# A change to a kernel

A Trainium2 kernel in raw Bass. Each change is traced through the code before it is run; then its result is given, and at the end why.

## The inputs

The reference program's inputs, by name, type and shape:

~~~text
x: float32 [3125, 64]
src: int32 [100000]
dst: int32 [100000]
edge_type_100: int32 [100000]
L0_gnn_W1: float32 [64, 64]
L0_gnn_b1: float32 [64]
L0_gnn_g1: float32 [64]
L0_gnn_be1: float32 [64]
L0_gnn_rm1: float32 [64]
L0_gnn_rv1: float32 [64]
L0_gnn_W2: float32 [64, 64]
L0_gnn_b2: float32 [64]
L0_gnn_g2: float32 [64]
L0_gnn_be2: float32 [64]
L0_gnn_rm2: float32 [64]
L0_gnn_rv2: float32 [64]
L1_gnn_W1: float32 [128, 128]
L1_gnn_b1: float32 [128]
L1_gnn_W2: float32 [128, 64]
L1_gnn_b2: float32 [64]
L2_gnn_init_rel: float32 [100, 64]
L2_gnn_c1_w_in: float32 [64, 128]
L2_gnn_c1_w_out: float32 [64, 128]
L2_gnn_c1_w_loop: float32 [64, 128]
L2_gnn_c1_w_rel: float32 [64, 128]
L2_gnn_c1_loop_rel: float32 [1, 64]
L2_gnn_c1_bias: float32 [128]
L2_gnn_c1_gamma: float32 [128]
L2_gnn_c1_beta: float32 [128]
L2_gnn_c2_w_in: float32 [128, 64]
L2_gnn_c2_w_out: float32 [128, 64]
L2_gnn_c2_w_loop: float32 [128, 64]
L2_gnn_c2_w_rel: float32 [128, 64]
L2_gnn_c2_loop_rel: float32 [1, 128]
L2_gnn_c2_bias: float32 [64]
L2_gnn_c2_gamma: float32 [64]
L2_gnn_c2_beta: float32 [64]
L3_gnn_W: float32 [64, 64]
L3_gnn_b: float32 [64]
L3_gnn_gamma: float32 [64]
L3_gnn_beta: float32 [64]
~~~

## The kernel

This version passes the check below. Parts that the changes do not touch are left out, as marked.

~~~python
from contextlib import ExitStack
import numpy as np
import concourse.bass as bass
from concourse import mybir
F32 = mybir.dt.float32
BF16 = mybir.dt.bfloat16
I32 = mybir.dt.int32
I16 = mybir.dt.int16
ALU = mybir.AluOpType
ACT = mybir.ActivationFunctionType
AX = mybir.AxisListType
P = 128
NODES = 3125
BLOCKS = 25
LO = NODES // BLOCKS
D = 64
EDGES = 100000
HALF = EDGES // 2
HP = P // 2
COLS = -(-HALF // HP)
LAST = HALF - (HP - 1) * COLS
BUCKETS = 2 * BLOCKS
TILES = HALF // P + HALF // P + BUCKETS + 2
GROUP = 4
GROUPS = TILES // GROUP
SLOTS = TILES * P
BANK = 512
BANKS = -(-NODES // BANK)
RELS = 100
# ... lines 30 to 35 stand in the diff
assert TILES % GROUP == 0 and TILES % CH == 0 and STEPS * 2 * SCATTER == COLS
assert HALF // P * 2 + 1 + BUCKETS <= TILES
def dft(d):
    n = np.arange(d)[:, None] * np.arange(d // 2)[None, :] * (2 * np.pi / d)
# ... lines 40 to 68 left out
        self.sem = ctx.enter_context(nc.semaphore(name))
        self.base = 0
class Chain:
    def __init__(self, eng, signal):
        self.eng, self.of, self.n, self.turn = eng, signal, signal.base, 0
    def __call__(self, ins):
        self.n += 1
        ins.then_inc(self.of.sem, 1)
        self.eng.wait_ge(self.of.sem, self.n + self.turn)
# ... lines 78 to 80 left out
    def close(self):
        self.of.base = self.n
def gnn_stack(nc, a, out):
    ctx = ExitStack()
    with ctx:
        used = {}
        def sb(name, shape, dt, c=ctx):
            used[name] = used.get(name, 0) + 1
            if used[name] > 1:
                name = f"{name}_{used[name]}"
            return c.enter_context(nc.sbuf_tensor(name, shape, dt))
        def signal(name):
            return Signal(ctx, nc, name)
        psum = ctx.enter_context(nc.psum_tensor("psum", [P, 8 * BANK], F32))
        load = signal("load")
        store = signal("store")
        vec = signal("vec")
        act_step = signal("act_step")
        pe_step = signal("pe_step")
        pool_step = signal("pool_step")
        passed = signal("passed")
# ... lines 102 to 107 stand in the diff
        loop_d = {d: nc.dram_tensor(f"loop_term{d}", [LO, BLOCKS * d], F32, kind="Internal").ap()
                  for d in (64, 128)}
        cst = sb("cst", [P, 3 * P + 8 + BLOCKS], F32)
        ident, before = cst[:, 0:P], cst[:, P:2 * P]
        iota = cst[:, 2 * P:3 * P]
# ... lines 113 to 115 left out
        lo_s = sb("lo_s", [P, TILES + GROUP], F32)
        gidx_s = sb("gidx_s", [P, TILES + 2 * GROUP], I32)
        bucket_r = sb("bucket_r", [1, GROUP + TILES], I16)
        deg_half = sb("deg_half", [LO, BUCKETS], F32)
        deg_in = sb("deg_in", [LO, BLOCKS], F32)
        ones_f = sb("ones_f", [P, P], F32)
# ... lines 122 to 128 stand in the diff
        rel2 = sb("rel2", [RELS, 2 * D], F32)
        sort = ExitStack()
        with sort:
            src_i = sb("src_i", [P, COLS], I32, sort)
            dst_i = sb("dst_i", [P, COLS], I32, sort)
            typ_i = sb("typ_i", [P, COLS], I32, sort)
            src_f = sb("src_f", [P, COLS], F32, sort)
            key = sb("key", [P, COLS], F32, sort)
            tmp = sb("tmp", [P, COLS], F32, sort)
            run = sb("run", [P, COLS], F32, sort)
            rank = sb("rank", [P, COLS], F32, sort)
            mask = sb("mask", [P, COLS], F32, sort)
            rec = sb("rec", [P, COLS, 4], F32, sort)
            row_i = sb("row_i", [P, COLS], I32, sort)
            cnt = sb("cnt", [P, BLOCKS], F32, sort)
            tot = sb("tot", [P, BLOCKS, 2], F32, sort)
            tot_i = sb("tot_i", [P, BLOCKS, 2], I32, sort)
            nt = sb("nt", [P, BLOCKS, 2], F32, sort)
            incl = sb("incl", [P, BLOCKS, 2], F32, sort)
# ... lines 148 to 153 stand in the diff
            with nc.Block() as block:
# ... lines 155 to 167 stand in the diff
            with nc.Block() as block:
                @block.sync
                def _(sp):
                    sp.dma_start(cst[:], a["const_small"]).then_inc(load.sem, 16)
                    n = 1
                    for t, name in ((src_i, "src"), (dst_i, "dst"), (typ_i, "edge_type_100")):
                        for h in range(2):
                            at = a[name][h * HALF:(h + 1) * HALF]
                            full = at[0:(HP - 1) * COLS].rearrange("(p c) -> p c", c=COLS)
                            rest = at[(HP - 1) * COLS:HALF].rearrange("(p c) -> p c", p=1)
                            sp.dma_start(t[h * HP:h * HP + HP - 1, :], full).then_inc(load.sem, 16)
                            sp.dma_start(t[h * HP + HP - 1:h * HP + HP, 0:LAST], rest).then_inc(load.sem, 16)
                            n += 2
                    sp.dma_start(rec_d[0:SLOTS, :].rearrange("(p t) w -> p (t w)", p=P),
                                 empty[:].rearrange("p t w -> p (t w)")).then_inc(store.sem, 16)
                    sp.wait_ge(load.sem, load.base + 16 * n)
                    sp.wait_ge(store.sem, store.base + 16)
                    load.base += 16 * n
                    store.base += 16
            with nc.Block() as block:
                @block.vector
# ... lines 189 to 201 stand in the diff
                    link(v.tensor_scalar(run[:], tmp[:], 1.0, None, ALU.mult))
                    link(v.tensor_scalar(base[:, 0:1], in_half[1], float(NODES), None, ALU.mult))
                    link(v.tensor_scalar(rec[:, :, 1], run[:], base[:, 0:1], None, ALU.add))
# ... lines 205 to 216 left out
            with nc.Block() as block:
                @block.tensor
                def _(pe):
                    nc.tensor.matmul(psum[:, 0:BLOCKS], before, cnt[:], start=True, stop=True)
                    for h in range(2):
                        last = nc.tensor.matmul(psum[:, BANK * (h + 1):BANK * (h + 1) + BLOCKS],
                                                in_half[h].to_broadcast([P, P]), cnt[:],
                                                start=True, stop=True)
                    last.then_inc(pe_step.sem, 1)
                @block.vector
                def _(dve):
                    link = Chain(dve, vec)
                    v = nc.vector
                    dve.wait_ge(pe_step.sem, pe_step.base + 1)
# ... lines 231 to 236 left out
                    link(v.tensor_copy(nt[:], tot_i[:]))
                    link(v.tensor_scalar(nt[:], nt[:], 1.0, None, ALU.max))
                    flat = nt[:].rearrange("p k h -> p (k h)")
# ... lines 240 to 245 stand in the diff
                    link(v.tensor_scalar(base[:], incl[:, :, 0], in_half[0], float(P), ALU.mult, ALU.mult))
                    link(v.tensor_scalar(base2[:], incl[:, :, 1], in_half[1], float(P), ALU.mult, ALU.mult))
                    link(v.tensor_tensor(base[:], base[:], base2[:], ALU.add))
# ... lines 249 to 271 left out
            with nc.Block() as block:
                @block.vector
                def _(dve):
                    def stage(h, first):
# ... lines 276 to 287 stand in the diff
                        for h in range(2):
                            pool.wait_ge(st_made.sem, k * 4 + 2 * h + 2)
                            pool.sem_inc(passed.sem)
                            for c in range(SCATTER):
                                nc.gpsimd.indirect_dma_start(
                                    rec_d, bass.IndirectOffsetOnAxis(ap=st_row[h][:, c:c + 1], axis=0),
                                    st_rec[h][:, c, :], None).then_inc(st_sent[h].sem, 16)
# ... lines 295 to 308 stand in the diff
                    sp.dma_start(rec_s[:].rearrange("p t w -> p (t w)"),
                                 rec_d[0:SLOTS, :].rearrange("(p t) w -> p (t w)", p=P)).then_inc(load.sem, 16)
                    sp.wait_ge(load.sem, load.base + 16)
                    load.base += 16
            with nc.Block() as block:
                @block.vector
                def _(dve):
# ... lines 316 to 318 left out
                    link(v.memset(lo_s[:], -1.0))
                    link(v.tensor_copy(lo_s[:, 0:TILES], rec_s[:, :, 0]))
                    link(v.memset(gidx_s[:], 0))
# ... lines 322 to 428 stand in the diff
        projected, evacuated = signal("projected"), signal("evacuated")
        with nc.Block() as block:
            @block.vector
            def _(dve):
# ... lines 433 to 454 stand in the diff
            with nc.Block() as block:
                @block.vector
                def _(dve):
                    link = Chain(dve, vec)
                    v = nc.vector
                    link(v.tensor_copy(parts[:, :, 0:D], h))
                    link(v.tensor_tensor(rem[:], h, parts[:, :, 0:D], ALU.subtract))
                    link(v.tensor_copy(parts[:, :, D:2 * D], rem[:]))
                    link(v.tensor_tensor(parts[:, :, 2 * D:3 * D], rem[:], parts[:, :, D:2 * D], ALU.subtract))
                    link.close()
            with nc.Block() as block:
                @block.tensor
                def _(pe):
                    with pe.Fori(0, BLOCKS // BLOCKS5) as i:
                        pe.wait_ge(agg_out.sem, i * BLOCKS5 + agg_out.base)
                        for k in range(BLOCKS5):
                            for s in range(BLOCKS):
                                mm = nc.tensor.matmul(psum[0:LO, k * BANK:k * BANK + 3 * D],
# ... lines 473 to 475 left out
                            mm.then_inc(agg_done.sem, 1)
                @block.vector
                def _(dve):
                    with dve.Fori(0, BLOCKS // BLOCKS5) as i:
                        for k in range(BLOCKS5):
                            dve.wait_ge(agg_done.sem, i * BLOCKS5 + k + 1 + agg_done.base)
                            nc.vector.tensor_reduce(
                                res[:, bass.ds(i * BLOCKS5 + k, 1), :].rearrange("p a f -> p (a f)"),
                                psum[0:LO, k * BANK:k * BANK + 3 * D].rearrange("p (c f) -> p f c", c=3),
                                AX.X, ALU.add).then_inc(agg_out.sem, 1)
                    dve.wait_ge(agg_out.sem, agg_out.base + BLOCKS)
            agg_done.base += BLOCKS
            agg_out.base += BLOCKS
        def project(ins, K, ws, res, M):
            C = len(ins)
            with ExitStack() as c:
                stage = sb("stage", [LO, C, BLOCKS5, K], F32, c)
                turn = sb("turn", [K, BLOCKS5, C * LO], F32, c)
                with nc.Block() as block:
                    @block.scalar
                    def _(act):
                        with act.Fori(0, BLOCKS // BLOCKS5) as i:
                            act.wait_ge(turned.sem, i * BLOCKS5 + turned.base)
                            for n in range(C):
                                nc.scalar.copy(stage[:, n, :, :], ins[n][:, bass.ds(i * BLOCKS5, BLOCKS5), :]).then_inc(staged.sem, 1)
                            for k in range(BLOCKS5):
                                act.wait_ge(turned.sem, i * BLOCKS5 + k + 1 + turned.base)
                                act.wait_ge(projected.sem, i * BLOCKS5 + projected.base)
                                nc.scalar.copy(turn[:, k, :], psum[0:K, k * BANK:k * BANK + C * LO]).then_inc(copied.sem, 1)
                    @block.tensor
                    def _(pe):
                        with pe.Fori(0, BLOCKS // BLOCKS5) as i:
                            pe.wait_ge(staged.sem, i * C + C + staged.base)
                            pe.wait_ge(copied.sem, i * BLOCKS5 + copied.base)
                            pe.sem_inc(passed.sem)
                            for k in range(BLOCKS5):
                                for n in range(C):
                                    mm = nc.tensor.transpose(psum[0:K, k * BANK + n * LO:k * BANK + (n + 1) * LO],
                                                             stage[:, n, k, :], ident[0:LO, 0:LO])
                                mm.then_inc(turned.sem, 1)
                            pe.wait_ge(evacuated.sem, i + evacuated.base)
                            for k in range(BLOCKS5):
                                pe.wait_ge(copied.sem, i * BLOCKS5 + k + 1 + copied.base)
                                for n in range(C):
                                    mm = nc.tensor.matmul(psum[0:LO, 5 * BANK + k * P:5 * BANK + k * P + M],
# ... lines 521 to 524 left out
                    def _(dve):
                        with dve.Fori(0, BLOCKS // BLOCKS5) as i:
                            dve.wait_ge(projected.sem, i * BLOCKS5 + BLOCKS5 + projected.base)
                            nc.vector.tensor_copy(
                                res[:, bass.ds(i * BLOCKS5, BLOCKS5), :],
                                psum[0:LO, 5 * BANK:5 * BANK + BLOCKS5 * P].rearrange("p (k m) -> p k m", m=P)[:, :, 0:M],
                            ).then_inc(evacuated.sem, 1)
                        dve.wait_ge(evacuated.sem, evacuated.base + BLOCKS // BLOCKS5)
# ... lines 533 to 544 left out
                def _(dve):
                    link = Chain(dve, vec)
                    steps(nc.vector, link)
                    link.close()
# ... lines 549 to 551 left out
                def _(act):
                    link = Chain(act, act_step)
                    link(step())
                    link.close()
# ... lines 556 to 558 left out
                def _(sp):
                    for dst, src in pairs:
                        sp.dma_start(dst, src).then_inc(load.sem, 16)
                    sp.wait_ge(load.sem, load.base + 16 * len(pairs))
            load.base += 16 * len(pairs)
        def store_all(pairs):
            with nc.Block() as block:
                @block.sync
                def _(sp):
                    for dst, src in pairs:
                        sp.dma_start(dst, src).then_inc(store.sem, 16)
                    sp.wait_ge(store.sem, store.base + 16 * len(pairs))
# ... lines 571 to 593 left out
        def batch_norm(y, m, gamma, beta):
            with ExitStack() as c:
# ... lines 596 to 598 left out
                def total(src, finish):
                    vector_steps(lambda v, link: link(v.tensor_reduce(part_sum[:], src.rearrange("p b m -> p m b"), AX.X, ALU.add)))
                    with nc.Block() as block:
                        @block.tensor
                        def _(pe):
                            nc.tensor.matmul(psum[0:LO, 0:m], ones_f[0:LO, 0:LO], part_sum[:],
                                             start=True, stop=True).then_inc(pe_step.sem, 1)
                        @block.vector
                        def _(dve):
                            dve.wait_ge(pe_step.sem, pe_step.base + 1)
                            link = Chain(dve, vec)
                            finish(nc.vector, link)
                            link.close()
# ... lines 612 to 619 left out
                def scale(v, link):
                    link(v.tensor_tensor(stat[:], stat[:], gamma, ALU.mult))
                    link(v.tensor_tensor(y, y, over_nodes(stat[:], m), ALU.mult))
# ... lines 623 to 629 stand in the diff
            w = sb("l0_w", [D, 2, D], F32, c)
            load_all([(vs[:, i, :], row(f"L0_gnn_{n}", D)) for i, n in enumerate(vectors)]
                     + [(w[:, i, :], a[f"L0_gnn_W{i + 1}"]) for i in range(2)])
            at = {n: vs[:, i, :] for i, n in enumerate(vectors)}
# ... lines 634 to 692 left out
        RING = 4
# ... lines 694 to 699 left out
        def edge_pass(d, acc, rel_parts):
            W = 3 * d // 2
            RS = 2 * d
# ... lines 703 to 864 left out
                def _(pe):
                    for j, (to, lhs, rhs, turned_) in enumerate(jobs):
                        k, m = to.shape
                        where = psum[0:k, j * BANK:j * BANK + m]
                        mm = nc.tensor.transpose(where, lhs, rhs) if turned_ else \
                            nc.tensor.matmul(where, lhs, rhs, start=True, stop=True)
                        mm.then_inc(pe_step.sem, 1)
                @block.vector
                def _(dve):
                    link = Chain(dve, vec)
                    for j, (to, *_) in enumerate(jobs):
                        k, m = to.shape
                        dve.wait_ge(pe_step.sem, pe_step.base + j + 1)
                        link(nc.vector.tensor_copy(to, psum[0:k, j * BANK:j * BANK + m]))
                    link.close()
            pe_step.base += len(jobs)
        load_all([(rel[:], a["L2_gnn_init_rel"])])
        def comp_layer(c, n, d, m, feats, rel_in, res, rel_next):
            W = 3 * d // 2
# ... lines 884 to 1008 left out
~~~

## The check

Each version is built for the chip and then run in the instruction-level simulator with its race detector on. The run must end, and the outputs must be finite and agree with the reference within bounds. A version can fail by a data race, a semaphore race, a deadlock, NaN or inf, wrong values, a read of memory that it has not written, or a refusal by the build. The simulator fills memory that was never written with NaN and refuses most reads of bytes that still belong to an earlier tile.

## Change 1, to the kernel above

~~~diff
--- before.py
+++ after.py
@@ -30,6 +30,9 @@
 CH = 104
 NCH = TILES // CH
 EPS = 1e-5
+QUAD = 4
+VR = 3
+SHIFT = 8
 SCATTER = 23
 STEPS = COLS // (2 * SCATTER)
 BLOCKS5 = 5
@@ -102,6 +105,8 @@
         rec_d = nc.dram_tensor("sorted_edges", [SLOTS + P, 4], F32, kind="Internal").ap()
         typ_d = nc.dram_tensor("sorted_types", [TILES + 2 * GROUP, P], BF16, kind="Internal").ap()
         adj_d = nc.dram_tensor("adj_saved", [LO, BLOCKS * NODES], BF16, kind="Internal").ap()
+        quads_d = nc.dram_tensor("fours", [1, (TILES + QUAD) * 4], I16, kind="Internal").ap()
+        bank_d = nc.dram_tensor("tile_banks", [2, TILES], F32, kind="Internal").ap()
         x_d = nc.dram_tensor("x_saved", [LO, BLOCKS * D], F32, kind="Internal").ap()
         table_d = {d: nc.dram_tensor(f"gather_table{d}", [2 * NODES, d], F32, kind="Internal").ap()
                    for d in (64, 128)}
@@ -122,7 +127,9 @@
         one_col = cst[:, 3 * P + 3:3 * P + 4]
         ones_b = sb("ones_b", [P, 1], BF16)
         first_tile_i = sb("first_tile_i", [1, BUCKETS + 2], I32)
-        x = sb("x", [LO, BLOCKS, D], F32)
+        first_tile_f = sb("first_tile_f", [P, BLOCKS], F32)
+        x_room = sb("x", [P, max(BLOCKS * D, 2 * (TILES + QUAD))], F32)
+        x = x_room[0:LO, 0:BLOCKS * D].rearrange("p (s d) -> p s d", s=BLOCKS)
         dinv = sb("dinv", [LO, BLOCKS], F32)
         dinv_half = sb("dinv_half", [LO, BLOCKS, 2], F32)
         rel = sb("rel", [RELS, D], F32)
@@ -148,6 +155,14 @@
             base = sb("base", [P, BLOCKS], F32, sort)
             base2 = sb("base2", [P, BLOCKS], F32, sort)
             empty = sb("empty", [P, TILES, 4], F32, sort)
+            dst_lo = sb("dst_lo", [P, COLS], F32, sort)
+            dst_block = sb("dst_block", [P, COLS], F32, sort)
+            zero_b = sb("zero_b", [P, P], BF16, sort)
+            oh_slo = [sb(f"oh_slo{h}", [P, SCATTER, LO], BF16, sort) for h in range(2)]
+            oh_sbk = [sb(f"oh_sbk{h}", [P, SCATTER, BUCKETS], BF16, sort) for h in range(2)]
+            oh_dlo = [sb(f"oh_dlo{h}", [P, SCATTER, LO], BF16, sort) for h in range(2)]
+            oh_dbk = [sb(f"oh_dbk{h}", [P, SCATTER, BLOCKS], BF16, sort) for h in range(2)]
+            deg_made, deg_used = signal("deg_made"), signal("deg_used")
             st_rec = [sb(f"st_rec{h}", [P, SCATTER, 4], F32, sort) for h in range(2)]
             st_row = [sb(f"st_row{h}", [P, SCATTER], I32, sort) for h in range(2)]
             st_made, st_sent = signal("staged"), [signal(f"sent{h}") for h in range(2)]
@@ -155,13 +170,14 @@
                 @block.vector
                 def _(dve):
                     link = Chain(dve, vec)
-                    for t, v in ((src_i, -1), (dst_i, 0), (typ_i, 0)):
+                    for t, v in ((src_i, -1), (dst_i, -1), (typ_i, 0)):
                         link(nc.vector.memset(t[:], v))
                     link(nc.vector.memset(empty[:, :, 0], -1.0))
                     link(nc.vector.memset(empty[:, :, 1], 0.0))
                     link(nc.vector.memset(empty[:, :, 2], float(P - 1)))
                     link(nc.vector.memset(empty[:, :, 3], 0.0))
                     link(nc.vector.memset(rank[:], 0.0))
+                    link(nc.vector.memset(zero_b[:], 0.0))
                     link(nc.vector.memset(ones_f[:], 1.0))
                     link(nc.vector.memset(ones_b[:], 1.0))
                     link.close()
@@ -189,13 +205,17 @@
                 def _(dve):
                     link = Chain(dve, vec)
                     v = nc.vector
+                    def divide(n, lo, block):
+                        link(v.tensor_scalar(row_i[:], n, 1.0 / BLOCKS, 0.02, ALU.mult, ALU.add))
+                        link(v.tensor_copy(tmp[:], row_i[:]))
+                        link(v.scalar_tensor_tensor(key[:], tmp[:], -float(BLOCKS), n, ALU.mult, ALU.add))
+                        link(v.tensor_scalar(mask[:], key[:], 0.0, None, ALU.is_lt))
+                        link(v.tensor_tensor(lo, tmp[:], mask[:], ALU.subtract))
+                        link(v.scalar_tensor_tensor(block, mask[:], float(BLOCKS), key[:], ALU.mult, ALU.add))
+                    link(v.tensor_copy(src_f[:], dst_i[:]))
+                    divide(src_f[:], dst_lo[:], dst_block[:])
                     link(v.tensor_copy(src_f[:], src_i[:]))
-                    link(v.tensor_scalar(row_i[:], src_f[:], 1.0 / BLOCKS, 0.02, ALU.mult, ALU.add))
-                    link(v.tensor_copy(tmp[:], row_i[:]))
-                    link(v.scalar_tensor_tensor(key[:], tmp[:], -float(BLOCKS), src_f[:], ALU.mult, ALU.add))
-                    link(v.tensor_scalar(mask[:], key[:], 0.0, None, ALU.is_lt))
-                    link(v.tensor_tensor(rec[:, :, 0], tmp[:], mask[:], ALU.subtract))
-                    link(v.scalar_tensor_tensor(run[:], mask[:], float(BLOCKS), key[:], ALU.mult, ALU.add))
+                    divide(src_f[:], rec[:, :, 0], run[:])
                     link(v.tensor_scalar(mask[:], src_f[:], 0.0, None, ALU.is_lt))
                     link(v.scalar_tensor_tensor(key[:], mask[:], 100.0, run[:], ALU.mult, ALU.add))
                     link(v.tensor_copy(tmp[:], dst_i[:]))
@@ -240,6 +260,7 @@
                     link(v.tensor_tensor_scan(incl[:].rearrange("p k h -> p (k h)"), flat, flat,
                                               0.0, ALU.add, ALU.bypass))
                     link(v.tensor_tensor(incl[:], incl[:], nt[:], ALU.subtract))
+                    link(v.tensor_copy(first_tile_f[:], incl[:, :, 0]))
                     link(v.memset(first_tile_i[:], TILES))
                     link(v.tensor_copy(first_tile_i[:, 0:BUCKETS],
                                        incl[0:1].rearrange("p k h -> p (k h)")))
@@ -276,12 +297,44 @@
                         at = bass.ds(first + h * SCATTER, SCATTER)
                         nc.vector.tensor_copy(st_row[h][:], row_i[:, at]).then_inc(st_made.sem, 1)
                         nc.vector.tensor_copy(st_rec[h][:], rec[:, at, :]).then_inc(st_made.sem, 1)
+                    def one_hots(h, first, n):
+                        dve.wait_ge(deg_used.sem, n)
+                        at = bass.ds(first + h * SCATTER, SCATTER)
+                        for to, of, size in ((oh_slo, rec[:, at, 0:1], LO), (oh_sbk, rec[:, at, 3:4], BUCKETS),
+                                             (oh_dlo, dst_lo[:, at].rearrange("p (g a) -> p g a", a=1), LO),
+                                             (oh_dbk, dst_block[:, at].rearrange("p (g a) -> p g a", a=1), BLOCKS)):
+                            ins = nc.vector.tensor_tensor(
+                                to[h][:], iota[:, 0:size].rearrange("p (a l) -> p a l", a=1).to_broadcast([P, SCATTER, size]),
+                                of.to_broadcast([P, SCATTER, size]), ALU.is_equal)
+                        ins.then_inc(deg_made.sem, 1)
+                    dve.sem_inc(deg_used.sem, 2)
                     for h in range(2):
                         stage(h, 0)
+                    for h in range(2):
+                        one_hots(h, 0, h + 1)
                     with dve.Fori(1, STEPS) as k:
                         for h in range(2):
                             dve.wait_ge(st_sent[h].sem, k * (16 * SCATTER))
                             stage(h, k * (2 * SCATTER))
+                            one_hots(h, k * (2 * SCATTER), k * 2 + (h + 1))
+                    dve.wait_ge(deg_used.sem, 2 * STEPS + 2)
+                    nc.vector.tensor_copy(deg_half[:], psum[0:LO, 0:BUCKETS]).then_inc(deg_made.sem, 1)
+                    nc.vector.tensor_copy(deg_in[:], psum[0:LO, BANK:BANK + BLOCKS]).then_inc(deg_made.sem, 1)
+                    dve.wait_ge(deg_made.sem, 2 * STEPS + 2)
+                @block.tensor
+                def _(pe):
+                    for bank, size in ((0, BUCKETS), (1, BLOCKS)):
+                        nc.tensor.matmul(psum[0:LO, bank * BANK:bank * BANK + size], zero_b[:, 0:LO], zero_b[:, 0:size],
+                                         start=True, stop=False, skip_group_check=True)
+                    with pe.Fori(0, STEPS) as k:
+                        for h in range(2):
+                            pe.wait_ge(deg_made.sem, k * 2 + (h + 1))
+                            for c in range(SCATTER):
+                                nc.tensor.matmul(psum[0:LO, 0:BUCKETS], oh_slo[h][:, c, :], oh_sbk[h][:, c, :],
+                                                 start=False, stop=False, skip_group_check=True)
+                                mm = nc.tensor.matmul(psum[0:LO, BANK:BANK + BLOCKS], oh_dlo[h][:, c, :], oh_dbk[h][:, c, :],
+                                                      start=False, stop=False, skip_group_check=True)
+                            mm.then_inc(deg_used.sem, 1)
                 @block.gpsimd
                 def _(pool):
                     with pool.Fori(0, STEPS) as k:
@@ -295,14 +348,18 @@
                     for h in range(2):
                         pool.wait_ge(st_sent[h].sem, 16 * SCATTER * STEPS)
         adj_stack = ExitStack()
-        adj_t = sb("adj", [LO, BLOCKS * NODES], BF16, adj_stack)
-        table = ExitStack()
-        dst_s = sb("dst_s", [P, TILES], F32, table)
+        ROW = TILES + QUAD
+        dst_s = x_room[:, 0:ROW]
+        key_s = x_room[:, ROW:2 * ROW]
         with ExitStack() as t1:
             rec_s = sb("rec_s", [P, TILES, 4], F32, t1)
             m1 = sb("m1", [P, TILES], F32, t1)
+            m2 = sb("m2", [P, TILES], F32, t1)
             typ_t = sb("typ_t", [CH, NCH, P], BF16, t1)
             none_b = sb("none_b", [2 * GROUP, P], BF16, t1)
+            lohi = sb("lohi", [CH, 2, NCH], F32, t1)
+            lohi_i = sb("lohi_i", [CH, 2, NCH], I32, t1)
+            start_col = sb("start_col", [P, 1], F32, t1)
             with nc.Block() as block:
                 @block.sync
                 def _(sp):
@@ -322,107 +379,233 @@
                     link(v.tensor_copy(gidx_s[:, 0:TILES], rec_s[:, :, 1]))
                     link(v.memset(bucket_r[:], 0))
                     link(v.tensor_copy(bucket_r[:, GROUP:], rec_s[0:1, :, 3]))
-                    link(v.tensor_scalar(m1[:], rec_s[:, :, 1], float(NODES), -float(NODES), ALU.is_ge, ALU.mult))
-                    link(v.tensor_tensor(dst_s[:], rec_s[:, :, 1], m1[:], ALU.add))
+                    link(v.tensor_scalar(m1[:], rec_s[:, :, 1], float(NODES), None, ALU.is_ge))
+                    link(v.memset(dst_s[:], -1.0))
+                    link(v.scalar_tensor_tensor(dst_s[:, 0:TILES], m1[:], -float(NODES), rec_s[:, :, 1], ALU.mult, ALU.add))
+                    link(v.tensor_tensor(m1[:], rec_s[:, :, 3], m1[:], ALU.subtract))
+                    link(v.memset(key_s[:], -1.0))
+                    link(v.scalar_tensor_tensor(key_s[:, 0:TILES], m1[:], LO / 2.0, lo_s[:, 0:TILES], ALU.mult, ALU.add))
+                    link(v.tensor_scalar(m1[:], lo_s[:, 0:TILES], 0.0, None, ALU.is_lt))
+                    link(v.scalar_tensor_tensor(m2[:], m1[:], -9999.0, dst_s[:, 0:TILES], ALU.mult, ALU.add))
+                    link(v.scalar_tensor_tensor(m1[:], m1[:], 9999.0, dst_s[:, 0:TILES], ALU.mult, ALU.add))
+                    link(v.tensor_tensor(first_tile_f[:], first_tile_f[:], ident[:, 0:BLOCKS], ALU.mult))
+                    link(v.tensor_reduce(start_col[:], first_tile_f[:], AX.X, ALU.add))
                     link.close()
             with nc.Block() as block:
                 @block.tensor
                 def _(pe):
                     for c in range(NCH):
-                        nc.tensor.transpose(psum[0:CH, c * BANK:c * BANK + P], rec_s[:, c * CH:(c + 1) * CH, 2],
-                                            ident).then_inc(pe_step.sem, 1)
-                @block.vector
-                def _(dve):
+                        if c > 1:
+                            pe.wait_ge(vec.sem, vec.base + 3 * (c - 1))
+                        for i, of in enumerate((rec_s[:, c * CH:(c + 1) * CH, 2], m1[:, c * CH:(c + 1) * CH],
+                                                m2[:, c * CH:(c + 1) * CH])):
+                            nc.tensor.transpose(psum[0:CH, (3 * (c % 2) + i) * BANK:(3 * (c % 2) + i) * BANK + P], of,
+                                                ident).then_inc(pe_step.sem, 1)
+                @block.vector
+                def _(dve):
+                    v = nc.vector
                     for c in range(NCH):
-                        dve.wait_ge(pe_step.sem, pe_step.base + c + 1)
-                        nc.vector.tensor_copy(typ_t[:, c, :], psum[0:CH, c * BANK:c * BANK + P]).then_inc(vec.sem, 1)
+                        at = [psum[0:CH, (3 * (c % 2) + i) * BANK:(3 * (c % 2) + i) * BANK + P] for i in range(3)]
+                        dve.wait_ge(pe_step.sem, pe_step.base + 3 * c + 3)
+                        v.tensor_copy(typ_t[:, c, :], at[0]).then_inc(vec.sem, 1)
+                        v.tensor_reduce(lohi[:, 0, c:c + 1], at[1], AX.X, ALU.min).then_inc(vec.sem, 1)
+                        v.tensor_reduce(lohi[:, 1, c:c + 1], at[2], AX.X, ALU.max).then_inc(vec.sem, 1)
+                    vec.base += 3 * NCH
+                    dve.wait_ge(vec.sem, vec.base)
+                    link = Chain(dve, vec)
+                    link(v.tensor_scalar(lohi[:, 1, :], lohi[:, 1, :], 0.0, None, ALU.max))
+                    link(v.tensor_tensor(lohi[:, 0, :], lohi[:, 0, :], lohi[:, 1, :], ALU.min))
+                    link(v.tensor_copy(lohi_i[:], lohi[:]))
+                    link(v.tensor_scalar(lohi_i[:], lohi_i[:], 9, None, ALU.arith_shift_right))
+                    link(v.tensor_copy(lohi[:], lohi_i[:]))
+                    link.close()
                 @block.sync
                 def _(sp):
-                    sp.wait_ge(vec.sem, vec.base + NCH)
+                    sp.wait_ge(vec.sem, vec.base)
                     sp.dma_start(typ_d[0:TILES, :].rearrange("(c t) p -> t c p", t=CH),
                                  typ_t[:]).then_inc(store.sem, 16)
                     sp.dma_start(typ_d[TILES:TILES + 2 * GROUP, :], none_b[:]).then_inc(store.sem, 16)
-                    sp.wait_ge(store.sem, store.base + 32)
-            pe_step.base += NCH
-            vec.base += NCH
-            store.base += 32
-        RING = 2
-        with table:
-            with ExitStack() as t2:
-                iota16 = sb("iota16", [P, NODES], I16, t2)
-                oh_dst = sb("oh_dst", [P, RING * NODES], BF16, t2)
-                oh_src = sb("oh_src", [P, RING * P], BF16, t2)
-                zeros = sb("zeros", [P, BANK], BF16, t2)
-                tile_made, tile_done, banks_free = signal("tile_made"), signal("tile_done"), signal("banks_free")
-                with nc.Block() as block:
-                    @block.gpsimd
-                    def _(pool):
-                        nc.gpsimd.iota(iota16[:], pattern=[[1, NODES]], base=0,
-                                       channel_multiplier=0).then_inc(pool_step.sem, 1)
-                        pool.wait_ge(pool_step.sem, pool_step.base + 1)
-                    @block.vector
-                    def _(dve):
-                        link = Chain(dve, vec)
-                        link(nc.vector.memset(zeros[:], 0.0))
-                        link.close()
-                pool_step.base += 1
-                with nc.Block() as block:
-                    @block.vector
-                    def _(dve):
-                        with dve.Fori(0, TILES // RING) as i:
-                            for u in range(RING):
-                                dve.wait_ge(tile_done.sem, i * RING + u + 1)
-                                nc.vector.tensor_scalar(oh_src[:, u * P:u * P + LO], iota16[:, 0:LO],
-                                                        lo_s[:, bass.ds(i * RING + u, 1)], None, ALU.is_equal)
-                                nc.vector.tensor_scalar(oh_dst[:, u * NODES:(u + 1) * NODES], iota16[:],
-                                                        dst_s[:, bass.ds(i * RING + u, 1)], None,
-                                                        ALU.is_equal).then_inc(tile_made.sem, 1)
-                    @block.tensor
-                    def _(pe):
-                        pe.sem_inc(tile_done.sem, RING)
-                        nc.tensor.matmul(psum[0:LO, 7 * BANK:8 * BANK], zeros[:, 0:LO], zeros[:],
-                                         start=True, stop=False, skip_group_check=True)
-                        with pe.Fori(0, BLOCKS) as b:
-                            for bank in range(BANKS):
-                                pe.wait_ge(banks_free.sem, b * BANKS + bank + 1)
-                                nc.tensor.matmul(psum[0:LO, bank * BANK:(bank + 1) * BANK], zeros[:, 0:LO], zeros[:],
-                                                 start=True, stop=False, skip_group_check=True)
-                            for h in range(2):
-                                t0 = pe.value_load(first_tile_i[0:1, bass.ds(b * 2 + h, 1)], min_val=0, max_val=TILES)
-                                t1_ = pe.value_load(first_tile_i[0:1, bass.ds(b * 2 + h + 1, 1)], min_val=0, max_val=TILES)
-                                with pe.Fori(t0, t1_) as t:
-                                    pe.wait_ge(tile_made.sem, t + 1)
-                                    lhs = oh_src[:, bass.ds((t % RING) * P, LO)]
-                                    for bank in range(BANKS):
-                                        w = min(BANK, NODES - bank * BANK)
-                                        nc.tensor.matmul(psum[0:LO, bank * BANK:bank * BANK + w], lhs,
-                                                         oh_dst[:, bass.ds((t % RING) * NODES + bank * BANK, w)],
-                                                         start=False, stop=False, skip_group_check=True)
-                                    nc.tensor.matmul(psum[0:LO, bass.ds(b * 2 + (7 * BANK + h), 1)], lhs, ones_b[:],
-                                                     start=False, stop=False,
-                                                     skip_group_check=True).then_inc(tile_done.sem, 1)
-                    @block.scalar
-                    def _(act):
-                        act.sem_inc(banks_free.sem, BANKS)
-                        with act.Fori(0, BLOCKS) as b:
-                            t1_ = act.value_load(first_tile_i[0:1, bass.ds(b * 2 + 2, 1)], min_val=0, max_val=TILES)
-                            act.wait_ge(tile_done.sem, t1_ + RING)
-                            for bank in range(BANKS):
-                                w = min(BANK, NODES - bank * BANK)
-                                nc.scalar.copy(adj_t[:, bass.ds(b * NODES + bank * BANK, w)],
-                                               psum[0:LO, bank * BANK:bank * BANK + w]).then_inc(banks_free.sem, 1)
-                        act.wait_ge(banks_free.sem, BANKS * (BLOCKS + 1))
-                        nc.scalar.copy(deg_half[:], psum[0:LO, 7 * BANK:7 * BANK + BUCKETS]).then_inc(act_step.sem, 1)
-                        act.wait_ge(act_step.sem, act_step.base + 1)
-                    @block.sync
-                    def _(sp):
-                        with sp.Fori(0, BLOCKS) as b:
-                            sp.wait_ge(banks_free.sem, b * BANKS + 2 * BANKS)
-                            sp.dma_start(adj_d[:, bass.ds(b * NODES, NODES)],
-                                         adj_t[:, bass.ds(b * NODES, NODES)]).then_inc(store.sem, 16)
-                        sp.wait_ge(store.sem, store.base + 16 * BLOCKS)
-                act_step.base += 1
-                store.base += 16 * BLOCKS
+                    for i in range(2):
+                        sp.dma_start(bank_d[i, :].rearrange("(c t) -> t c", t=CH),
+                                     lohi[:, i, :], allow_slow_non_contiguous=True).then_inc(store.sem, 16)
+                    sp.wait_ge(store.sem, store.base + 64)
+                    store.base += 64
+            pe_step.base += 3 * NCH
+        with ExitStack() as t1:
+            def row_of(name, dt=F32):
+                return sb(name, [1, ROW], dt, t1)
+            quads = sb("quads", [1, ROW, 4], I16, t1)
+            tiles_i = sb("tiles_i", [P, TILES], I32, t1)
+            starts = sb("starts", [P, TILES], F32, t1)
+            first, last, same, nth, nth_i, blocked, lead, q_first, q_end, t_a = (
+                row_of(n, I32 if n == "nth_i" else F32) for n in
+                ("first", "last", "same", "nth", "nth_i", "blocked", "lead", "q_first", "q_end", "t_a"))
+            with nc.Block() as block:
+                @block.gpsimd
+                def _(pool):
+                    nc.gpsimd.iota(tiles_i[:], pattern=[[1, TILES]], base=0,
+                                   channel_multiplier=0).then_inc(pool_step.sem, 1)
+                @block.sync
+                def _(sp):
+                    sp.wait_ge(vec.sem, vec.base + 2)
+                    for i, to in enumerate((first, last)):
+                        sp.dma_start(to[:, 0:TILES], bank_d[i:i + 1, :]).then_inc(load.sem, 16)
+                @block.tensor
+                def _(pe):
+                    pe.wait_ge(vec.sem, vec.base + 4)
+                    for i, (a0, a1) in enumerate(((0, BANK), (BANK, TILES))):
+                        nc.tensor.matmul(psum[0:1, a0:a1], ones_f[0:BLOCKS, 0:1], starts[0:BLOCKS, a0:a1],
+                                         start=True, stop=True).then_inc(pe_step.sem, 1)
+                @block.vector
+                def _(dve):
+                    link = Chain(dve, vec)
+                    v = nc.vector
+                    link(v.memset(first[:], 99.0))
+                    link(v.memset(last[:], -99.0))
+                    link(v.memset(same[:], 0.0))
+                    dve.wait_ge(pool_step.sem, pool_step.base + 1)
+                    link(v.tensor_scalar(starts[:], tiles_i[:], start_col[:], None, ALU.is_equal))
+                    dve.wait_ge(pe_step.sem, pe_step.base + 2)
+                    link(v.tensor_scalar(same[:, 0:TILES], psum[0:1, 0:TILES], -1.0, 1.0, ALU.mult, ALU.add))
+                    link(v.tensor_tensor_scan(nth[:], same[:], same[:], 0.0, ALU.mult, ALU.add))
+                    link(v.tensor_copy(nth_i[:], nth[:]))
+                    link(v.tensor_scalar(nth_i[:], nth_i[:], QUAD - 1, None, ALU.bitwise_and))
+                    link(v.tensor_scalar(lead[:], nth_i[:], 0.0, None, ALU.is_equal))
+                    link(v.memset(lead[:, TILES:], 0.0))
+                    dve.wait_ge(load.sem, load.base + 32)
+                    link(v.tensor_copy(q_first[:], first[:]))
+                    link(v.tensor_copy(q_end[:], last[:]))
+                    for k in range(1, QUAD):
+                        n = ROW - k
+                        link(v.tensor_scalar(blocked[:, 0:n], nth[:, k:], float(k), 99.0, ALU.is_lt, ALU.mult))
+                        link(v.tensor_tensor(t_a[:, 0:n], first[:, k:], blocked[:, 0:n], ALU.add))
+                        link(v.tensor_tensor(q_first[:, 0:n], q_first[:, 0:n], t_a[:, 0:n], ALU.min))
+                        link(v.tensor_tensor(t_a[:, 0:n], last[:, k:], blocked[:, 0:n], ALU.subtract))
+                        link(v.tensor_tensor(q_end[:, 0:n], q_end[:, 0:n], t_a[:, 0:n], ALU.max))
+                    link(v.tensor_scalar(q_first[:], q_first[:], float(BANKS - 1), None, ALU.min))
+                    link(v.tensor_scalar(q_end[:], q_end[:], 0.0, 1.0, ALU.max, ALU.add))
+                    link(v.tensor_copy(quads[:, :, 0], q_first[:]))
+                    link(v.tensor_copy(quads[:, :, 1], q_end[:]))
+                    link(v.tensor_tensor(t_a[:], q_end[:], q_first[:], ALU.subtract))
+                    link(v.tensor_tensor(t_a[:], t_a[:], lead[:], ALU.mult))
+                    link(v.tensor_tensor_scan(nth[:], t_a[:], t_a[:], 0.0, ALU.add, ALU.bypass))
+                    link(v.tensor_tensor(nth[:], nth[:], t_a[:], ALU.subtract))
+                    link(v.tensor_tensor(nth[:], nth[:], q_first[:], ALU.subtract))
+                    link(v.tensor_scalar(quads[:, :, 2], nth[:], float(SHIFT), None, ALU.add))
+                    link(v.tensor_tensor_scan(nth[:], lead[:], lead[:], 0.0, ALU.add, ALU.bypass))
+                    link(v.tensor_tensor(quads[:, :, 3], nth[:], lead[:], ALU.subtract))
+                    link.close()
+            pool_step.base += 1
+            load.base += 32
+            pe_step.base += 2
+            with nc.Block() as block:
+                @block.sync
+                def _(sp):
+                    sp.dma_start(quads_d, quads[:].rearrange("p t w -> p (t w)")).then_inc(store.sem, 16)
+                    sp.wait_ge(store.sem, store.base + 16)
+            store.base += 16
+        adj_t = sb("adj", [LO, BLOCKS * NODES], BF16, adj_stack)
+        with ExitStack() as t2:
+            quads = sb("quads", [1, ROW, 4], I16, t2)
+            iota16 = sb("iota16", [P, BANKS * BANK], I16, t2)
+            oh_dst = sb("oh_dst", [P, VR * QUAD * BANK], BF16, t2)
+            oh_src = sb("oh_src", [P, VR * QUAD * P], BF16, t2)
+            zeros = sb("zeros", [P, BANK], BF16, t2)
+            src_made, dst_made, dst_used = signal("src_made"), signal("dst_made"), signal("dst_used")
+            banks_free = signal("banks_free")
+            with nc.Block() as block:
+                @block.gpsimd
+                def _(pool):
+                    nc.gpsimd.iota(iota16[:], pattern=[[1, BANKS * BANK]], base=0,
+                                   channel_multiplier=0).then_inc(pool_step.sem, 1)
+                    pool.wait_ge(pool_step.sem, pool_step.base + 1)
+                @block.vector
+                def _(dve):
+                    link = Chain(dve, vec)
+                    link(nc.vector.memset(zeros[:], 0.0))
+                    link.close()
+                @block.sync
+                def _(sp):
+                    sp.dma_start(quads[:].rearrange("p t w -> p (t w)"), quads_d).then_inc(load.sem, 16)
+                    sp.wait_ge(load.sem, load.base + 16)
+            pool_step.base += 1
+            load.base += 16
+            def block_tiles(eng, b):
+                return [eng.value_load(first_tile_i[0:1, bass.ds(b * 2 + e, 1)], min_val=0, max_val=TILES)
+                        for e in (0, 2)]
+            def four(eng, regs, t):
+                eng.load(regs, quads[0:1, bass.ds(t, 1), :].rearrange("p a w -> p (a w)"))
+                return [eng.snap(r, min_val=lo, max_val=hi) for r, lo, hi in
+                        zip(regs, (0, 1, 0, 0), (BANKS - 1, BANKS, BANKS * TILES, TILES))]
+            with nc.Block() as block:
+                @block.vector
+                def _(dve):
+                    regs = [dve.alloc_register(f"four_v{i}") for i in range(4)]
+                    with dve.Fori(0, BLOCKS) as b:
+                        t0, t1_ = block_tiles(dve, b)
+                        with dve.Fori(t0, t1_, QUAD) as t:
+                            first_bank, end_bank, visits, number = four(dve, regs, t)
+                            dve.wait_ge(dst_used.sem, visits + first_bank + 1)
+                            for k in range(QUAD):
+                                ins = nc.vector.tensor_scalar(
+                                    oh_src[:, bass.ds((number % VR) * (QUAD * P) + k * P, LO)],
+                                    iota16[:, bass.ds(b * LO, LO)], key_s[:, bass.ds(t + k, 1)], None, ALU.is_equal)
+                            ins.then_inc(src_made.sem, 1)
+                            with dve.Fori(first_bank, end_bank) as bank:
+                                v = dve.snap(visits + bank, min_val=0, max_val=BANKS * TILES)
+                                dve.wait_ge(dst_used.sem, v + 1)
+                                for k in range(QUAD):
+                                    ins = nc.vector.tensor_scalar(
+                                        oh_dst[:, bass.ds((v % VR) * (QUAD * BANK) + k * BANK, BANK)],
+                                        iota16[:, bass.ds(bank * BANK, BANK)], dst_s[:, bass.ds(t + k, 1)],
+                                        None, ALU.is_equal)
+                                ins.then_inc(dst_made.sem, 1)
+                @block.tensor
+                def _(pe):
+                    regs = [pe.alloc_register(f"four_p{i}") for i in range(4)]
+                    pe.sem_inc(dst_made.sem, SHIFT)
+                    pe.sem_inc(dst_used.sem, SHIFT + VR)
+                    with pe.Fori(0, BLOCKS) as b:
+                        t0, t1_ = block_tiles(pe, b)
+                        for bank in range(BANKS):
+                            pe.wait_ge(banks_free.sem, b * BANKS + bank + 1)
+                            nc.tensor.matmul(psum[0:LO, bank * BANK:(bank + 1) * BANK], zeros[:, 0:LO], zeros[:],
+                                             start=True, stop=False, skip_group_check=True)
+                        with pe.Fori(t0, t1_, QUAD) as t:
+                            first_bank, end_bank, visits, number = four(pe, regs, t)
+                            pe.wait_ge(src_made.sem, number + 1)
+                            pe.sem_inc(passed.sem)
+                            with pe.Fori(first_bank, end_bank) as bank:
+                                v = pe.snap(visits + bank, min_val=0, max_val=BANKS * TILES)
+                                pe.wait_ge(dst_made.sem, v + 1)
+                                for k in range(QUAD):
+                                    mm = nc.tensor.matmul(
+                                        psum[0:LO, bass.ds(bank * BANK, BANK)],
+                                        oh_src[:, bass.ds((number % VR) * (QUAD * P) + k * P, LO)],
+                                        oh_dst[:, bass.ds((v % VR) * (QUAD * BANK) + k * BANK, BANK)],
+                                        start=False, stop=False, skip_group_check=True)
+                                mm.then_inc(dst_used.sem, 1)
+                @block.scalar
+                def _(act):
+                    act.sem_inc(banks_free.sem, BANKS)
+                    regs = [act.alloc_register(f"four_a{i}") for i in range(4)]
+                    with act.Fori(0, BLOCKS) as b:
+                        t1_ = act.value_load(first_tile_i[0:1, bass.ds(b * 2 + 2, 1)], min_val=0, max_val=TILES)
+                        first_bank, _, visits, _ = four(act, regs, t1_)
+                        act.wait_ge(dst_used.sem, visits + first_bank + VR)
+                        for bank in range(BANKS):
+                            w = min(BANK, NODES - bank * BANK)
+                            nc.scalar.copy(adj_t[:, bass.ds(b * NODES + bank * BANK, w)],
+                                           psum[0:LO, bank * BANK:bank * BANK + w]).then_inc(banks_free.sem, 1)
+                    act.wait_ge(banks_free.sem, BANKS * (BLOCKS + 1))
+                @block.sync
+                def _(sp):
+                    with sp.Fori(0, BLOCKS) as b:
+                        sp.wait_ge(banks_free.sem, b * BANKS + 2 * BANKS)
+                        sp.dma_start(adj_d[:, bass.ds(b * NODES, NODES)],
+                                     adj_t[:, bass.ds(b * NODES, NODES)]).then_inc(store.sem, 16)
+                    sp.wait_ge(store.sem, store.base + 16 * BLOCKS)
+            store.base += 16 * BLOCKS
         adj = adj_t[:].rearrange("p (s l h) -> p s h l", s=BLOCKS, h=BLOCKS)
         agg_done, agg_out = signal("agg_done"), signal("agg_out")
         staged, turned, copied = signal("dense_staged"), signal("turned"), signal("copied")
@@ -433,22 +616,6 @@
                 for s in (agg_out, turned, copied, projected, evacuated):
                     dve.sem_inc(s.sem)
                     s.base = 1
-        def degrees_in():
-            with nc.Block() as block:
-                @block.tensor
-                def _(pe):
-                    with pe.Fori(0, BLOCKS) as d:
-                        for s in range(BLOCKS):
-                            mm = nc.tensor.matmul(psum[0:LO, bass.ds(d, 1)], adj[:, s, bass.ds(d, 1), :].rearrange("p a l -> p (a l)"),
-                                                  ones_b[0:LO, :], start=(s == 0), stop=(s == BLOCKS - 1))
-                        mm.then_inc(agg_done.sem, 1)
-                @block.vector
-                def _(dve):
-                    dve.wait_ge(agg_done.sem, agg_done.base + BLOCKS)
-                    link = Chain(dve, vec)
-                    link(nc.vector.tensor_copy(deg_in[:], psum[0:LO, 0:BLOCKS]))
-                    link.close()
-            agg_done.base += BLOCKS
         def aggregate(c, h, res):
             parts = sb("agg_parts", [LO, BLOCKS, 3 * D], BF16, c)
             rem = sb("agg_rem", [LO, BLOCKS, D], F32, c)
@@ -623,7 +790,6 @@
                     link(v.tensor_tensor(y, y, over_nodes(beta, m), ALU.add))
                 vector_steps(scale)
         load_all([(x[:].rearrange("p b f -> p (b f)"), a["x"].rearrange("(p b) f -> p (b f)", b=BLOCKS))])
-        degrees_in()
         with ExitStack() as c:
             vectors = ["b1", "g1", "be1", "rm1", "rv1", "b2", "g2", "be2", "rm2", "rv2"]
             vs = sb("l0_vectors", [LO, len(vectors), D], F32, c)
~~~

### Trace

1. Hunks, in order (COLS=782, STEPS=17, TILES=832, NCH=8, BANKS=7, ROW=836).
- Constants QUAD=4, VR=3, SHIFT=8.
- DRAM `quads_d`, `bank_d`.
- `first_tile_f`; `x` becomes a view of `x_room` [128,1672].
- Sort buffers `dst_lo`, `dst_block`, `zero_b`, four one-hot pairs; `deg_made`, `deg_used`.
- `dst_i` padding becomes -1; `zero_b` memset.
- `divide` applied to dst, then src.
- `first_tile_f` copied from `incl[:, :, 0]`.
- Degrees accumulated in PSUM banks 0 and 1 during the scatter.
- `dst_s`, `key_s` placed in `x_room`; `m2`, `lohi`, `start_col`; `adj` allocated later.
- Three transposes per chunk in banks 0–5; quad table; new adjacency loop with `src_made`, `dst_made`, `dst_used`, `banks_free`.
- `degrees_in` and its call removed.

2. `divide`. For n=-1: -0.02 converts to 0, key=-1, mask=1, lo=-1, block=24. Padding matches no `iota` column and counts in no degree. For n=3124: 124.98 truncates to 124 (key 24) or rounds to 125 (key -1, corrected to 124, 24). The old `deg_in[l, d]` came from `"p (s l h) -> p s h l"`, so dst=25l+h, the same split. The lines that write `rec[:, :, 3]` and route padding rows are left out.

3. Degree ring. Can DVE overwrite `oh_*[h]` under PE? `deg_used` = 2 + groups done. Trip (k=1,h=0) waits for 3, so group (0,0) is done. Trip (8,1) waits for 18, so 16 groups are done, including (7,1). Trip (16,1) waits for 34, covering (15,1). PE waits `deg_made >= k * 2 + (h + 1)`, 1 to 34. The final `deg_used >= 36` needs all 34 groups before DVE reads banks 0 and 1, and `deg_made` ends at 36. PE increments only follow `deg_made`, which follows `dve.sem_inc(deg_used.sem, 2)`. The zero matmuls with `start=True` target different banks and cover exactly the accumulated columns; the Trainium skill ("PSUM — Partial Sum Buffer") requires the `start=True` of a group's first matmul. Only the fourth one-hot carries the increment. The four write separate tensors on a strict FIFO queue; their completion order is not stated, so this stays a residual risk.

4. Keys. `m1` = h, then bucket − h = 2b, and key = 2b·62.5 + lo = 125b + lo, taking bucket = 2b+h as `first_tile_i`'s `(k h)` order has it. Empty slots give 0 + (-1) = -1. Columns 832–835 hold the -1 memsets. `m2` is formed before `m1` is overwritten in place. `start_col` is written on all 128 partitions.

5. Transposes. Chunk c uses banks 3(c%2)+i. PE at c=2 waits `vec.base + 3`, which is chunk 0's three reads; c=7 waits +18, chunks 0–5. The PE body is traced before `vec.base += 3 * NCH`, so it sees the old base. DVE reads after `pe_step.base + 3 * c + 3`, while PE writes the other triple, so no bank is shared. SP is traced after `link.close()` and waits for the last chain step. Four DMAs give 64. An empty tile yields max(-9999,0)=0 and min(9999,0)=0, bank 0 only. 3124>>9 = 6.

6. Quad table. SP's `vec.base + 2` follows the memsets of `first` and `last`. PE's `+ 4` follows the `starts` write. The matmuls are 512 and 320 columns wide, one bank each. `nt >= 1` makes the 25 starts distinct, so `same` is 0 or 1, and `nth` restarts at each block. `blocked` and `t_a` are read only over `0:n`, just written; `t_a[:]` is later written whole. For a lead tile, `nth[t+k] < k` holds exactly when t+k lies in another block or past 832. Entry 2 plus `first_bank` equals 8 + j0, where j0 is the number of visits before the quad. Its lowest value is 0−6+8=2, and the highest is about 233·7+8, inside int16 and the snap range.

7. Adjacency ring. Visit j has v = 8+j; `dst_used` = 11 + done and `dst_made` = 8 + made.
- DVE `dst_used >= v + 1` needs done ≥ j−2. Visits 0–2 pass at once, and visit 3 needs visit 0, the previous user of slot v%3. Visit 100 needs 0–97.
- `oh_src`: the same wait at j0 covers visits up to j0−3. Each lead has first ≤ last, so every quad has at least one visit, and quad number−3 ends by j0−3.
- PE `dst_made >= v + 1` needs made ≥ j+1. Could DVE's increment mix with the 8? DVE increments only after `dst_used >= 9`, which comes from PE's second `sem_inc`, issued after the first.
- ACT waits 8 + j0(next block) + 3, meaning every visit of block b. For b=24, `first_tile_i[50]` = 832; entry 832 has `q_first` 6 and `lead` 0, so the wait is total + 11, the final value.
- Zero matmuls carry no increment, but the Trainium skill ("TensorE: Matmul & The Clock Gate") states that matmuls end in program order, so the block's last visit covers them.
- PE re-zeroes a bank after `banks_free >= b * BANKS + bank + 1`. For b=1, bank 0, that is 8, ACT's first copy.
- No cycle arises: DVE waits on earlier visits only, and ACT on visits that PE runs before it blocks.

8. Indices. t+k ≤ 831+3 < 836. `iota16` reaches 6·512+512 = 3584, its size; b=24 reads 3000–3124. Tiles of the next block inside a quad have keys outside 125b..125b+124 and add zero. `oh_src` columns 125–127 are never read. Whether the builder bounds `bank` by 6, accepts the integer immediates for shift and AND, and has registers for three nested loops is not shown; the Trainium skill does not say.

9. Space at the adjacency stage: `adj` 156250 B; `quads` 6688, `iota16` 7168, `oh_dst` 12288, `oh_src` 3072, `zeros` 1024, sum 30240; printed persistent tiles 18922. Total 205412 B against about 212992, a margin of 7.4 KiB before padding. The sort stage adds 36412 B without `adj` present. Later layers grow by 388 B, and their total cannot be formed.

10. Removals and reuse. `degrees_in` took its own `agg_done` wait together with `agg_done.base += BLOCKS`, so `aggregate` stays consistent. `deg_half` and `deg_in` are now written in the scatter block. `load_all` fills `x` completely in a later block than the last `key_s` and `dst_s` reads, within the same tensor. The second `quads` is filled by DMA and waited on before its block ends.

11. Weighing. No printed line gives a certain fault. The possible ones, by order met, are a build refusal on the dynamic loops or integer operands, then a race report on the un-incremented one-hots of step 3. The riskiest new access is the rewrite of `oh_src` slot `number % VR`, closed by `dve.wait_ge(dst_used.sem, visits + first_bank + 1)`. The forecast is a pass.

Verdict before the run: it passes the check (chance of passing: 62 in 100).

### Result

The version read memory that it had not written, or went out of bounds.

~~~text
RuntimeError: Attempt to read data for sbuf tensor start_col (id: 62) accessed memory that's potentially conflicting with
  - same (line 94, 
~~~

## Trying a fix

The message says that a read of `start_col` touches bytes that conflict with `same`; it is cut after "(line 94, ". `start_col` is allocated on the first `t1` stack, which closes before the second opens, yet `link(v.tensor_scalar(starts[:], tiles_i[:], start_col[:], None, ALU.is_equal))` reads it there. Laid out from one origin, the first stack puts `start_col` at byte 22400 per partition; the second puts `same` at 20064 to 23408, and `link(v.memset(same[:], 0.0))` comes before the read. The allocation with `t1`, added by the change, set it off. A repair can keep those bytes through both scopes. `adj_stack` does so without a permanent tile. The other printed tiles of the first stack are not read in the second, since `first` and `last` come through `bank_d`.

~~~diff
--- before.py
+++ after.py
@@ -349,4 +349,5 @@
                         pool.wait_ge(st_sent[h].sem, 16 * SCATTER * STEPS)
         adj_stack = ExitStack()
+        start_col = sb("start_col", [P, 1], F32, adj_stack)
         ROW = TILES + QUAD
         dst_s = x_room[:, 0:ROW]
@@ -360,5 +361,4 @@
             lohi = sb("lohi", [CH, 2, NCH], F32, t1)
             lohi_i = sb("lohi_i", [CH, 2, NCH], I32, t1)
-            start_col = sb("start_col", [P, 1], F32, t1)
             with nc.Block() as block:
                 @block.sync
~~~

`start_col` now lies below both `t1` stacks and is released with `adj`, so `same` cannot take its bytes. No semaphore count moves. The added space is 4 bytes, or 32 if padded, against a margin of about 7.4 KiB at the adjacency stage; `adj_stack` is likely closed before the later layers. The remaining risk is a fault that this one hid: the dynamic loops, the integer operands, or the new rings. A pass is more likely than not. Chance of passing: 77 in 100.

The patched version ran through, but was refused by a rule of the check.

~~~text
loaded_wait: it waits on a semaphore against a value that is loaded from memory and that nothing bounds; a chip waits for ever on a negative one: load it with value_load(min_val=, max_val=), which asserts them, or wait against max(value, 0): ['Activation_tmp_1433', 'DVE_tmp_1085', 'DVE_tmp_1155', 'PE_tmp_1309', 'PE_tmp_1320']
~~~

### A second try, on top of the first

The first fault is gone: the patched version ran through, and another one that it hid now shows. The rule `loaded_wait` names five waits against loaded values that nothing bounds. They match the waits built on `four`: on DVE `visits + first_bank + 1` and `v + 1`, on PE `number + 1` and `v + 1`, on ACT `visits + first_bank + VR`. The change's `eng.load(regs, ...)` reads the four entries raw, and `eng.snap` with `min_val` evidently does not count as the asserted bound. `t0` and `t1_` come through `value_load` and are not named. A repair can assert the range at the load, as the message proposes. Doing it in `four` covers all five waits, `v` included, as it sums `visits` and a loop index that starts at `first_bank`.

~~~diff
--- before.py
+++ after.py
@@ -534,16 +534,15 @@
                 return [eng.value_load(first_tile_i[0:1, bass.ds(b * 2 + e, 1)], min_val=0, max_val=TILES)
                         for e in (0, 2)]
-            def four(eng, regs, t):
-                eng.load(regs, quads[0:1, bass.ds(t, 1), :].rearrange("p a w -> p (a w)"))
-                return [eng.snap(r, min_val=lo, max_val=hi) for r, lo, hi in
-                        zip(regs, (0, 1, 0, 0), (BANKS - 1, BANKS, BANKS * TILES, TILES))]
-            with nc.Block() as block:
-                @block.vector
-                def _(dve):
-                    regs = [dve.alloc_register(f"four_v{i}") for i in range(4)]
+            def four(eng, t):
+                return [eng.value_load(quads[0:1, bass.ds(t, 1), i:i + 1].rearrange("p a w -> p (a w)"),
+                                       min_val=lo, max_val=hi) for i, (lo, hi) in
+                        enumerate(zip((0, 1, 0, 0), (BANKS - 1, BANKS, BANKS * TILES, TILES)))]
+            with nc.Block() as block:
+                @block.vector
+                def _(dve):
                     with dve.Fori(0, BLOCKS) as b:
                         t0, t1_ = block_tiles(dve, b)
                         with dve.Fori(t0, t1_, QUAD) as t:
-                            first_bank, end_bank, visits, number = four(dve, regs, t)
+                            first_bank, end_bank, visits, number = four(dve, t)
                             dve.wait_ge(dst_used.sem, visits + first_bank + 1)
                             for k in range(QUAD):
@@ -563,5 +562,4 @@
                 @block.tensor
                 def _(pe):
-                    regs = [pe.alloc_register(f"four_p{i}") for i in range(4)]
                     pe.sem_inc(dst_made.sem, SHIFT)
                     pe.sem_inc(dst_used.sem, SHIFT + VR)
@@ -573,5 +571,5 @@
                                              start=True, stop=False, skip_group_check=True)
                         with pe.Fori(t0, t1_, QUAD) as t:
-                            first_bank, end_bank, visits, number = four(pe, regs, t)
+                            first_bank, end_bank, visits, number = four(pe, t)
                             pe.wait_ge(src_made.sem, number + 1)
                             pe.sem_inc(passed.sem)
@@ -589,8 +587,7 @@
                 def _(act):
                     act.sem_inc(banks_free.sem, BANKS)
-                    regs = [act.alloc_register(f"four_a{i}") for i in range(4)]
                     with act.Fori(0, BLOCKS) as b:
                         t1_ = act.value_load(first_tile_i[0:1, bass.ds(b * 2 + 2, 1)], min_val=0, max_val=TILES)
-                        first_bank, _, visits, _ = four(act, regs, t1_)
+                        first_bank, _, visits, _ = four(act, t1_)
                         act.wait_ge(dst_used.sem, visits + first_bank + VR)
                         for bank in range(BANKS):
~~~

Every loaded entry is now asserted at its load, so the sums in the five waits have a lower bound of at least 0. The ranges hold: banks 0 to 6, ends 1 to 7, entry 2 from 2 upward, and entry 832 gives 6 and 1. No count or space changes, and the values already ran through. The risks are `value_load` refusing an I16 operand, register pressure inside the loops, and the rule not following `v` through `snap`. Chance of passing: 77 in 100.

The patched version passed the check.

The run confirms that the bounded loads satisfy `loaded_wait` and that every asserted range held on this input; the patched version was not run on a chip. The patch cures both faults and keeps the quad loop and its overlap. By steps 6 and 7 no loaded entry was negative before the second try either, so that try changes no wait value; it adds the asserted bounds that the rule asks for. It gives up the single four-entry load: each use now makes four loads, and ACT loads two entries that it does not use. Whether the rule needs all four loads bounded was not tested alone.

## Why change 1 failed

Once a scoped tensor's stack is closed, its bytes may go to a later tensor; the simulator refuses most reads of bytes that a later tensor has written. The scope comes from the code, the refusal from the message. Before the change there was no `start_col`.

The second rule comes from the check's message: a wait against a loaded value needs a bound, since a chip waits for ever on a negative one. The old loop waited on `t + 1` and `t1_ + RING`, with `t0` and `t1_` from `value_load`.

On a chip (not run) the overlap is likely harmless by coincidence: `same` has one partition, the memset writes 0.0 there, and `start_col` on partition 0 holds block 0's first tile, the exclusive prefix 0. Partitions 1 to 24 are untouched, and the next write to `same` follows the read.

The trace in hindsight. Step 4 closed with "`start_col` is written on all 128 partitions". That is true, but says nothing of whether the tensor was still allocated at its read. Step 6 passed over the reading line with "PE's `+ 4` follows the `starts` write" and checked only semaphores. Step 10, "Removals and reuse", followed `x_room` and the second `quads` across stacks but not `start_col`. Step 1 listed the name without its stack. Step 11 was false in saying "No printed line gives a certain fault": the allocation and the read are both printed, and the check refuses such a read. Step 2 overstated a point that did not matter here: padding's `dst_block` of 24 does match an `iota` column, and it counts in no degree only because its `dst_lo` of -1 matches none.

The repeated name `t1` hides the boundary between the two stacks.

Steps 6 and 7 worked out the quad entries and the waits, and the asserted ranges then held in the run. They did not ask whether the load itself asserts a range; step 6 checked entry 2 against the range given to `snap`. The raw `eng.load` in `four` was printed beside the `value_load` in `block_tiles`, but the rule that separates them became known only from the second message.

The recounted semaphore values and space sums hold for the failing version (18922, 30240, 36412, 388). The one-hots without an increment, named as a risk in steps 3 and 11, stand unchanged in the patched version; that pass settles nothing about the chip.

To carry over. When a change adds SBUF tensors under scoped `ExitStack`s, note the stack each one is allocated in and check that its last read lies inside that stack, above all where two successive stacks share a variable name. Where a wait's count is loaded from memory, check also that it is bounded: for example, the load asserts its range, or the wait is against max(value, 0).
